# A change to a kernel

A Trainium2 kernel in raw Bass. Each change is traced through the code before it is run; then its result is given, and at the end why.

## The inputs

From the reference program:

~~~python
kernel_name = 'mk_gnn_ffn_d1_gnn_r8_d2da37'
~~~

The reference program's inputs, by name, type and shape:

~~~text
x: float32 [6250, 256]
src: int32 [200000]
dst: int32 [200000]
L0_gnn_W1: float32 [256, 256]
L0_gnn_b1: float32 [256]
L0_gnn_W2: float32 [256, 256]
L0_gnn_b2: float32 [256]
L0_gnn_W3: float32 [256, 256]
L0_gnn_b3: float32 [256]
L0_ffn_attention_mask: float32 [8, 1, 1, 512]
L0_ffn_wr: float32 [256, 1]
L0_ffn_br: float32 [1]
L0_ffn_w1: float32 [256, 1024]
L0_ffn_b1: float32 [1024]
L0_ffn_w2: float32 [1024, 256]
L0_ffn_b2: float32 [256]
~~~

## The kernel

This version passes the check below. Parts that the changes do not touch are left out, as marked.

~~~python
from contextlib import ExitStack
import numpy as np
import concourse.bass as bass
from concourse import mybir
ALU = mybir.AluOpType
ACT = mybir.ActivationFunctionType
AX = mybir.AxisListType
F32 = mybir.dt.float32
F16 = mybir.dt.float16
I32 = mybir.dt.int32
RED = bass.bass_isa.ReduceOp
P = 128
D = 256
HALVES = D // P
N = 6250
TILES = -(-N // P)
NP = TILES * P
LAST = N - (TILES - 1) * P
E = 200000
EJ = 13
ET = P * EJ
EFULL = E // (EJ * P)
EREST = E - EFULL * EJ * P
W = 16
HW = W // 2
WB = HW * TILES
WC = 2 * WB
WINDOWS = NP // W
WP = 98
WG = WINDOWS // WP
BLK = 448
BLOCKS = NP // BLK
PAIRS = BLOCKS // 2
BW = BLK // W
GW = P // W
HG = GW // 2
PT = 2
KC = 7
CHUNKS = TILES // KC
PAD = 8191
HID = 4 * D
HM = HID // P
KEEP = max(1, int(0.5 * N)) - 1
# ... lines 44 to 49 stand in the diff
def build(nc, x, src, dst, gw, gb, wr, br, w1, b1, w2, b2, out):
    ctx = ExitStack()
    with ctx:
        def sb(name, shape, dt):
            return ctx.enter_context(nc.sbuf_tensor(name, shape, dt))
        def sem(name):
# ... lines 56 to 68 stand in the diff
        peaks = sb("peaks", [P, TILES], F32)
        route = sb("route", [P, TILES], F32)
        gw_sb = sb("gw_sb", [P, 3, HALVES, D], F32)
        gb_sb = sb("gb_sb", [P, 3, HALVES], F32)
        small = sb("small", [P, 64], F32)
        smalli = sb("smalli", [P, 8], I32)
        hh = big_a[:].bitcast(F16).rearrange("p (q n) -> p q n", q=2)
        blocks16 = [big_a[:].bitcast(F16)[:, 0:TILES * BLK].rearrange("p (s d) -> p s d", s=TILES),
                    big_b[:].rearrange("p (s d) -> p s d", s=TILES)]
        chunk = big_b[:].rearrange("p (c k d) -> p c k d", c=CHUNKS, k=KC)
        nodes = big_a[:].rearrange("p (t d) -> p t d", t=TILES)
        c_init = sem("c_init")
        with nc.Block() as block:
            @block.gpsimd
            def _(pool):
                pool.memset(ident[:], 0.0).then_inc(c_init, 1)
                pool.wait_ge(c_init, 1)
                pool.affine_select(out=ident[:], in_=ident[:], compare_op=ALU.not_equal, fill=1.0, base=0,
                                   pattern=[[-1, P]], channel_multiplier=1).then_inc(c_init, 1)
            @block.vector
            def _(dve):
                dve.memset(ones[:], 1.0)
                dve.memset(ones16[:], 1.0)
            @block.sync
            def _(sp):
                s = sem("s_weights")
                for l in range(3):
                    sp.dma_start(gw_sb[:, l], gw[l].rearrange("(k p) n -> p k n", p=P)).then_inc(s, 16)
# ... lines 97 to 116 stand in the diff
        key_r = tmp[:, 3 * ET:4 * ET]
# ... lines 118 to 132 stand in the diff
        base_i = sb("base_i", [P, WINDOWS], I32)
        thr = sb("thr", [WP, 2, WG], F32)
        thr_i = sb("thr_i", [WP, 2, WG], I32)
        ends = sb("ends", [P, 2, EJ], F32)
        found = sb("found", [WP, 2, WG], F32)
        table = sb("table", [WP, WG, 2], I32)
        ranges = sb("ranges", [1, 2 * WINDOWS], I32)
        zeros16 = sb("zeros16", [P, BLK], F16)
        place = sb("place", [P, 2 * P - W], F16)
# ... lines 142 to 148 stand in the diff
            with nc.Block() as block:
                @block.gpsimd
                def _(pool):
                    pool.iota(iota_i, pattern=[[1, ET]], base=0, channel_multiplier=0).then_inc(e_pool, 1)
                    pool.iota(base_i[:], pattern=[[1, WINDOWS]], base=0, channel_multiplier=0).then_inc(e_pool, 1)
                    pool.iota(thr_i[:, 0, :], pattern=[[W, WG]], base=0, channel_multiplier=W * WG).then_inc(e_pool, 1)
                    pool.iota(thr_i[:, 1, :], pattern=[[W, WG]], base=W, channel_multiplier=W * WG).then_inc(e_pool, 1)
                    pool.memset(place[:], 0.0).then_inc(e_pool, 1)
# ... lines 157 to 162 stand in the diff
                    for h in range(2):
                        pool.affine_select(out=spread[0:W, h], in_=spread[0:W, h], compare_op=ALU.not_equal, fill=1.0,
                                           base=TILES - HW * h * TILES, pattern=[[-1, TILES + WB]],
                                           channel_multiplier=TILES).then_inc(e_pool, 1)
                @block.sync
                def _(sp):
                    sp.wait_ge(e_pad, 2)
                    rows = lambda a: a[0:EFULL * EJ * P].rearrange("(p e) -> p e", p=EFULL)
                    rest = lambda a: a[EFULL * EJ * P:E].rearrange("(p e) -> p e", p=1)
                    sp.dma_start(dst_i[0:EFULL, :], rows(dst)).then_inc(e_rows, 16)
                    sp.dma_start(dst_i[EFULL:EFULL + 1, 0:EREST], rest(dst)).then_inc(e_rows, 16)
                    sp.dma_start(src_i[0:EFULL, :], rows(src)).then_inc(e_rows, 16)
                    sp.dma_start(src_i[EFULL:EFULL + 1, 0:EREST], rest(src)).then_inc(e_rows, 16)
                    sp.wait_ge(e_ends, 2)
                    sp.dma_start(tile_ends.rearrange("a (p j) -> p a j", p=P), ends[:]).then_inc(e_rt, 16)
                    sp.wait_ge(e_rt, 16)
                    sp.dma_start(low_b, tile_ends[0:1, :].broadcast_to([P, ET])).then_inc(e_bc, 16)
                    sp.dma_start(high_b, tile_ends[1:2, :].broadcast_to([P, ET])).then_inc(e_bc, 16)
                    sp.wait_ge(e_table, 1)
                    sp.dma_start(ranges[0:1, :], table[:].rearrange("p g c -> p (g c)")).then_inc(e_tload, 16)
                    sp.wait_ge(e_tload, 16)
                @block.vector
                def _(dve):
                    n = [0]
                    def done(ins):
                        n[0] += 1
                        ins.then_inc(e_dve, 1)
                        dve.wait_ge(e_dve, n[0])
# ... lines 191 to 213 left out
                    for g in range(WG):
# ... lines 215 to 218 left out
                                                      ALU.is_lt, ALU.mult))
                        done(dve.tensor_reduce(found[:, 1, g:g + 1], scratch[0:WP], AX.X, ALU.max))
                    done(dve.tensor_scalar(found[:, 0, :], found[:, 0, :], -1.0, float(ET), ALU.mult, ALU.add))
# ... lines 222 to 227 stand in the diff
                        r, j0, k = g // 4, 4 * (g % 4), min(4, EJ - 4 * (g % 4))
                        rows = (key_r, slo_r)[r]
                        if g == 0:
                            pe.wait_ge(e_dve, 8)
                        if g == 4:
                            pe.wait_ge(e_dve, 10)
# ... lines 234 to 244 stand in the diff
        def load_ranges(e, group):
            regs = [e.alloc_register(f"range{i}_{nc.next_id()}") for i in range(2 * GW)]
            e.reg_load(regs, ranges[0:1, bass.ds(group * 2 * GW, 2 * GW)])
            return regs
        with nc.Block() as block:
            @block.vector
            def _(dve):
                item = dve.alloc_register("item")
                dve.reg_mov(item, 0)
                with dve.Fori(0, TILES) as group:
                    regs = load_ranges(dve, group)
                    dve.tensor_copy(own_base[:, 0], base[:, bass.ds(group * GW, GW)]).then_inc(based, 1)
                    dve.wait_ge(based, group + 1)
                    dve.sem_inc(passed, 1)
                    for u in range(GW):
                        with dve.Fori(regs[2 * u], regs[2 * u + 1], PT) as t:
                            t = in_table(dve, t)
                            for i in range(PT):
                                n = dve.snap(dve.snap(item) + (i + 1))
                                dve.wait_ge(used, n)
                                dve.tensor_scalar(olo[:, i * P:(i + 1) * P], iota16[:, 0:P],
                                                  slo_t[:, bass.ds(t + i, 1)], None, ALU.is_equal)
# ... lines 267 to 272 stand in the diff
            def _(pe):
                pe.sem_inc(used, PT)
                item = pe.alloc_register("pitem")
                pe.reg_mov(item, 0)
                def windows(group, regs, half):
                    for u in range(half * HG, half * HG + HG):
                        b = u % 2
                        own = pe.snap(group * -1 + TILES)
                        pe.wait_ge(evac, group * GW + u + 1)
# ... lines 282 to 285 left out
                        with pe.Fori(regs[2 * u], regs[2 * u + 1], PT) as t:
                            for i in range(PT):
                                n = pe.snap(pe.snap(item) + (i + 1))
                                pe.wait_ge(hot, n)
                                for h in range(2):
                                    mm = pe.matmul(pw[b][:, h, 0:WB], olo[:, i * P:(i + 1) * P],
                                                   ohi[:, i * WC + h * WB:i * WC + h * WB + WB], start=False,
                                                   stop=False, skip_group_check=True)
                                mm.then_inc(used, 1)
                            pe.reg_add(item, item, PT)
                        pe.matmul(pw[b][:, 1, 0:1], zeros16[:, 0:P], zeros16[:, 0:1], start=False, stop=True,
                                  skip_group_check=True).then_inc(win, 1)
                def start_degrees(b):
                    built, summed = pe.snap(b * BW + BW + 2), pe.snap(b + 2)
# ... lines 300 to 305 stand in the diff
                                       .rearrange("p o d -> p (o d)"), start=False, stop=False, skip_group_check=True)
# ... lines 307 to 312 stand in the diff
                        regs = load_ranges(pe, group)
# ... lines 314 to 483 stand in the diff
            return ctx.enter_context(nc.sbuf_tensor(f"{name}{l}", shape, F32))
        def ps(name):
            return ctx.enter_context(nc.psum_tensor(f"{name}{l}", [P, 512], F32))
        ap = [[ps(f"agg{par}_{f}_") for f in range(HALVES)] for par in range(2)]
        hp = [ps(f"next{i}_") for i in range(2)]
        tmp = sb("tmp", [P, HALVES, BLK])
        fresh = sb("fresh", [P, HALVES, 2 * BLK])
        a_in = [sem(f"a_in{l}_{k}") for k in range(CHUNKS)]
        a_used, a_passed, a_scaled, a_out = (sem(f"{n}{l}") for n in ("a_used", "a_passed", "a_scaled", "a_out"))
        g_mm, g_h, g_peak = (sem(f"{n}{l}") for n in ("g_product", "g_h", "g_peak"))
# ... lines 494 to 500 stand in the diff
            junk = sb("junk", [P, D])
            stats, aggr, rstd = sb("stats", [P, PT7, BN]), sb("aggr", [P, PT7, 2]), sb("rstd", [P, PT7])
            xn = sb("xn", [P, PT7, D])
            xt = sb("xt", [P, HALVES, PT7 * P])
            x_in, x_pad, wr_in, own, root, n_t, n_o, n_st, x_free = (sem(n) for n in (
                "x_in", "x_pad", "wr_in", "own", "root", "xn_turned", "xn_out", "xn_stored", "xt_free"))
        OWN = 4 * PT7 + 3
        with nc.Block() as block:
            @block.sync
            def _(sp):
                def fetch(b):
                    for k in range(CHUNKS):
                        if not isinstance(b, int) or b > 0:
                            sp.wait_ge(a_used, b * CHUNKS - CHUNKS + k + 1 if isinstance(b, int)
                                       else sp.snap(b * CHUNKS - CHUNKS + k + 1, min_val=1))
                            sp.sem_inc(a_passed, 1)
# ... lines 517 to 519 left out
                def store(p):
                    sp.wait_ge(n_o, p * PT7 + PT7 + 1)
                    sp.sem_inc(a_passed, 1)
                    sp.dma_start(turned_xn[bass.ds(p, 1)].rearrange("o p n -> (o p) n"),
                                 xt[:].rearrange("p f n -> p (f n)")).then_inc(n_st, 16)
# ... lines 525 to 530 stand in the diff
                else:
                    sp.sem_inc(x_free, 1)
                    sp.dma_start(wr_b[:], wr.rearrange("d o -> o d").broadcast_to([P, D])).then_inc(wr_in, 16)
                    sp.wait_ge(m_lo, len(PIECES))
                    full = (TILES - 1) * P
                    sp.dma_start(feat[:, 0:TILES - 1, :], x[0:full, :].rearrange("(t p) d -> p t d", p=P)).then_inc(x_in, 16)
                    sp.wait_ge(x_pad, 1)
                    sp.dma_start(feat[0:LAST, TILES - 1, :], x[full:N, :]).then_inc(x_in, 16)
# ... lines 539 to 548 left out
            def _(pe):
                pe.sem_inc(g_mm, 1)
                if last:
                    pe.sem_inc(n_t, 1)
                def aggregate(b, par, first=False):
                    pe.wait_ge(a_scaled, b * HALVES + 2)
                    for k in range(TILES):
# ... lines 556 to 562 stand in the diff
                                               chunk[:, k // KC, k % KC, :], start=(k == 0 and q == 0),
                                               stop=(k == TILES - 1 and q == 1))
                        if k % KC == KC - 1:
                            mm.then_inc(a_used, 1)
                def onward(p):
                    pe.wait_ge(a_out, p * 2 * HALVES + 2 * HALVES + HALVES)
# ... lines 569 to 602 left out
                    turn_xn(PAIRS - 2)
                onward(PAIRS - 1)
                if last:
# ... lines 606 to 613 stand in the diff
                dve.wait_ge(m_v, 3)
                dve.tensor_scalar(scale.bitcast(I32), expo, -1.0, float((127 + 127 + 13) << 23), ALU.mult,
# ... lines 616 to 626 stand in the diff
                if last:
                    dve.sem_inc(own, 1)
                    dve.wait_ge(m_lo, len(PIECES))
                    dve.memset(feat[:, TILES - 1, :], 0.0).then_inc(x_pad, 1)
                def scaled(b, par):
                    dve.wait_ge(a_used, b * CHUNKS + CHUNKS)
                    for f in range(HALVES):
                        dve.wait_ge(a_out, b * HALVES + f + 1)
                        dve.tensor_tensor(tmp[:, f], ap[par][f][:, 0:BLK], dinv_row[:, bass.ds(b * BLK, BLK)],
                                          ALU.mult).then_inc(a_scaled, 1)
# ... lines 637 to 690 left out
            @block.scalar
            def _(act):
                act.preload_act_table(ACT.Identity)
# ... lines 694 to 703 stand in the diff
                        act.wait_ge(a_scaled, b * HALVES + f + 1 + 2 * HALVES)
                        act.activation(fresh[:, f, par * BLK:(par + 1) * BLK], tmp[:, f],
                                       ACT.Identity if last else ACT.Relu, bias=gb_sb[:, l, f:f + 1],
                                       scale=unscale).then_inc(a_out, 1)
                def root_of(p):
                    act.wait_ge(own, p * OWN + 2 * PT7 + 1 + 1)
                    act.activation(rstd[:], rstd[:], ACT.Sqrt).then_inc(root, 1)
# ... lines 711 to 730 left out
                        root_of(p)
                out_block(BLOCKS - 1, 1, PAIRS - 1)
                if last:
# ... lines 734 to 743 stand in the diff
            return ctx.enter_context(nc.sbuf_tensor(name, shape, dt))
        free = big_b[:].bitcast(F32)
        w1_sb = sb("w1_sb", [P, HALVES, HID])
        w2_sb = free[:, 0:HM * D].rearrange("p (m n) -> p m n", m=HM)
        hid = free[:, HM * D:HM * D + HM * PT7 * P].rearrange("p (m n) -> p m n", m=HM)
        xt = big_a[:].rearrange("p (c f n) -> p c f n", c=PAIRS, f=HALVES)
        b2_b, b1_sb, br_b = sb("b2_b", [P, D]), sb("b1_sb", [P, HM]), sb("br_b", [P, 1])
        summed = sb("summed", [P, 2, D])
# ... lines 752 to 757 left out
        psz = [ctx.enter_context(nc.psum_tensor(f"fp{i}", [P, 512], F32)) for i in range(8)]
        count = psz[6]
        counts = psz[7]
        w_in, x_in, s_c, s_v, s_part, s_count, s_m = (sem(n) for n in (
            "weights_in", "xt_in", "constants", "choice_step", "partial_count", "count_ready", "ties_ready"))
# ... lines 763 to 766 left out
            def _(pool):
                pool.iota(token[:], pattern=[[P, TILES]], base=0, channel_multiplier=1).then_inc(s_c, 1)
                pool.memset(tri[:], 1.0).then_inc(s_c, 1)
                pool.wait_ge(s_c, 2)
                pool.affine_select(out=tri[:], in_=tri[:], compare_op=ALU.is_gt, fill=0.0, base=0,
                                   pattern=[[1, P]], channel_multiplier=-1).then_inc(s_c, 1)
# ... lines 773 to 798 left out
                def done(ins):
                    n[0] += 1
                    ins.then_inc(s_v, 1)
                    dve.wait_ge(s_v, n[0])
# ... lines 803 to 893 left out
            def _(act):
                act.preload_act_table(ACT.Gelu_apprx_tanh)
                act.wait_ge(w_in, 80)
                with act.Fori(0, PAIRS) as c:
                    for m in range(HM):
                        for g in range(2):
                            r = (2 * m + g) % 4
                            act.wait_ge(h_mm, c * 2 * HM + 2 * m + g + 1)
                            if m == 0 and g == 0:
                                act.wait_ge(y_mm, c * PT7 + 1)
                            act.activation(hid[:, m, g * BLK:(g + 1) * BLK], psz[r][:, 0:BLK], ACT.Gelu_apprx_tanh,
                                           bias=b1_sb[:, m:m + 1]).then_inc(h_act, 1)
# ... lines 906 to 921 left out
~~~

## The check

Each version is built for the chip and then run in the instruction-level simulator with its race detector on. The run must end, and the outputs must be finite and agree with the reference within bounds. A version can fail by a data race, a semaphore race, a deadlock, NaN or inf, wrong values, a read of memory that it has not written, or a refusal by the build. The simulator fills memory that was never written with NaN and refuses most reads of bytes that still belong to an earlier tile.

## Change 1, to the kernel above

~~~diff
--- before.py
+++ after.py
@@ -44,6 +44,7 @@
 ASCALE = 0.25
 EPS = 1e-5
 BN = 6
+LAG = 2
 PT7 = 2 * BLK // P
 PIECES = (0, 1, 3, 7, 14, 21, 28, 35, 42)
 CHOICE_STEPS = 6 + 1 + 31 * 3 + 1
@@ -56,13 +57,16 @@
             return ctx.enter_context(nc.semaphore(name))
         adj = nc.dram_tensor("adj", (BLOCKS, P, TILES * BLK), F16, kind="Internal").ap()
         tile_ends = nc.dram_tensor("tile_ends", (2, ET), F32, kind="Internal").ap()
+        roots = nc.dram_tensor("roots", (PAIRS + 1, 2 * BLK), F32, kind="Internal").ap()
         turned_xn = nc.dram_tensor("turned_xn", (PAIRS, P, 2 * BLK * HALVES), F32, kind="Internal").ap()
         big_a = sb("big_a", [P, TILES * D], F32)
         big_b = sb("big_b", [P, TILES * BLK], F16)
-        feat = sb("feat", [P, TILES, D], F32)
-        dinv_all = sb("dinv_all", [P, BLK + NP], F32)
-        dinv_row = dinv_all[:, BLK:BLK + NP]
-        dinv_col = sb("dinv_col", [P, TILES], F32)
+        feat_all = sb("feat", [P, LAG + TILES, D], F32)
+        feat = feat_all[:, LAG:LAG + TILES, :]
+        row_space = sb("row_space", [P, BLK + NP], F32)
+        dinv_row = row_space[:, 0:NP]
+        root_col = sb("root_col", [P, PT7 + TILES], F32)
+        dinv_col = root_col[:, PT7:PT7 + TILES]
         ident = sb("ident", [P, P], F32)
         ones = sb("ones", [P, P], F32)
         ones16 = sb("ones16", [P, P], F16)
@@ -97,20 +101,20 @@
                     with nc.allow_non_contiguous_dma(reason="a bias of 256 values"):
                         sp.dma_start(gb_sb[:, l], gb[l].rearrange("(k p) -> p k", p=P)).then_inc(s, 16)
                 sp.wait_ge(s, 96)
-        build_adjacency(nc, sem, src, dst, adj, tile_ends, big_a, big_b, dinv_all, dinv_col, feat, ident, ones16, blocks16)
-        project_input(nc, sem, x, nodes, feat, ident, gw_sb, dinv_all, dinv_col, peaks)
+        build_adjacency(nc, sem, src, dst, x, adj, tile_ends, roots, big_a, big_b, row_space, root_col, feat_all, ident,
+                        ones, ones16, gw_sb, small, blocks16)
         for l in range(3):
             layer(nc, sem, l, adj, feat, hh, chunk, dinv_row, dinv_col, gw_sb, gb_sb, small, smalli, peaks, ident,
-                  x, wr, route, turned_xn)
+                  roots, x, wr, route, turned_xn)
         finish(nc, sem, feat, big_a, big_b, ones, small, smalli, route, turned_xn, br, w1, b1, w2, b2, out)
-def build_adjacency(nc, sem, src, dst, adj, tile_ends, big_a, big_b, dinv_all, dinv_col, feat, ident, ones16, blocks16):
+def build_adjacency(nc, sem, src, dst, x, adj, tile_ends, roots, big_a, big_b, row_space, root_col, feat_all, ident,
+                    ones, ones16, gw_sb, small, blocks16):
     with ExitStack() as ctx:
         def sb(name, shape, dt):
             return ctx.enter_context(nc.sbuf_tensor(name, shape, dt))
         def ps(name, shape, dt):
             return ctx.enter_context(nc.psum_tensor(name, shape, dt))
-        dinv_row = dinv_all[:, BLK:BLK + NP]
-        tmp = feat[:].rearrange("p t d -> p (t d)")
+        tmp = feat_all[:].rearrange("p t d -> p (t d)")
         dst_i = tmp[:, 0:ET].bitcast(I32)
         src_i = tmp[:, ET:2 * ET].bitcast(I32)
         dst_f = tmp[:, 2 * ET:3 * ET]
@@ -118,15 +122,25 @@
         slo_r = tmp[:, 4 * ET:5 * ET]
         low_b = tmp[:, 5 * ET:6 * ET]
         high_b = tmp[:, 6 * ET:7 * ET]
-        iota_i = dinv_row[:, 0:ET].bitcast(I32)
-        up = dinv_row[:, ET:2 * ET]
-        down = dinv_row[:, 2 * ET:3 * ET]
-        key_t = tmp[:, 0:ET]
-        slo_t = tmp[:, ET:2 * ET]
-        slots = PT
-        ohi = tmp[:, 2 * ET:2 * ET + slots * WC // 2].bitcast(F16)
-        olo = tmp[:, 2 * ET + slots * WC // 2:2 * ET + slots * (WC + P) // 2].bitcast(F16)
-        scratch = big_a[:, 0:ET]
+        spare = lambda i: big_a[:, i * ET:(i + 1) * ET]
+        scratch, iota_i, up, down = spare(0), spare(1).bitcast(I32), spare(2), spare(3)
+        at = [0]
+        def space(n):
+            at[0] += n
+            return row_space[:, at[0] - n:at[0]]
+        key_t = space(ET)
+        slo_t = space(ET)
+        ohi = space(PT * WC // 2).bitcast(F16)
+        olo = space(PT * P // 2).bitcast(F16)
+        xs = space(PT7 * D).rearrange("p (t d) -> p t d", t=PT7)
+        normed = space(D)
+        turned = space(D)
+        root_pair = sb("root_pair", [P, 2 * BLK], F32)
+        moments = sb("moments", [P, 4], F32)
+        junk = sb("junk", [P, D], F32)
+        total, minus_mean, spread_of, rstd = (moments[:, i:i + 1] for i in range(4))
+        eps_sb = sb("eps", [P, 1], F32)
+        absw = sb("absw", [P, HALVES, D], F32)
         iota16 = sb("iota16", [P, WC], F16)
         base = sb("base", [P, WINDOWS], F32)
         own_base = sb("own_base", [P, 2, GW], F32)
@@ -142,7 +156,7 @@
         spread = sb("spread", [P, 2, TILES + WB], F16)
         e_pad, e_rows, e_dve, e_pool, e_ends, e_rt, e_tr = (sem(n) for n in (
             "e_pad", "e_rows", "e_dve", "e_pool", "e_ends", "e_roundtrip", "e_transposed"))
-        e_zero = sem("e_zero")
+        e_zero, e_colsum = sem("e_zero"), sem("e_colsum")
         e_bc, e_table, e_tload = sem("e_bc"), sem("e_table"), sem("e_tload")
         with ExitStack() as c2:
             tp = [c2.enter_context(nc.psum_tensor(f"tp{i}", [P, 4, P], F32)) for i in range(8)]
@@ -157,6 +171,10 @@
                     pool.memset(spread[:], 0.0).then_inc(e_pool, 1)
                     pool.memset(zeros16[:], 0.0).then_inc(e_pool, 1)
                     pool.memset(big_b[:].bitcast(F32), 0.0).then_inc(e_zero, 1)
+                    pool.memset(xs, 0.0).then_inc(e_zero, 1)
+                    pool.memset(normed, 0.0).then_inc(e_zero, 1)
+                    pool.memset(root_pair[:], 0.0).then_inc(e_zero, 1)
+                    pool.memset(eps_sb[:], EPS).then_inc(e_zero, 1)
                     pool.wait_ge(e_pool, 7)
                     pool.affine_select(out=place[0:W], in_=place[0:W], compare_op=ALU.not_equal, fill=1.0,
                                        base=P - W, pattern=[[-1, 2 * P - W]], channel_multiplier=1).then_inc(e_pool, 1)
@@ -222,6 +240,10 @@
                     done(dve.scalar_tensor_tensor(found[:, 1, :], found[:, 0, :], 1.0, found[:, 1, :], ALU.add, ALU.max))
                     done(dve.tensor_copy(table[:, :, 0], found[:, 0, :]))
                     dve.tensor_copy(table[:, :, 1], found[:, 1, :]).then_inc(e_table, 1)
+                    done(dve.scalar_tensor_tensor(absw[:], gw_sb[:, 0], -1.0, gw_sb[:, 0], ALU.mult, ALU.max))
+                    dve.wait_ge(e_colsum, 1)
+                    done(dve.tensor_reduce(small[:, 1:2], tp[0][:, 0:2, :].rearrange("p k n -> p (k n)"), AX.X, ALU.max))
+                    done(dve.tensor_scalar(small[:, 1:2], small[:, 1:2], 1.01 * D ** 0.5, None, ALU.mult))
                 @block.tensor
                 def _(pe):
                     for g in range(8):
@@ -234,11 +256,19 @@
                         for j in range(k):
                             mm = pe.transpose(tp[g][:, j, :], rows[:, (j0 + j) * P:(j0 + j + 1) * P], ident[:])
                         mm.then_inc(e_tr, 1)
+                    pe.wait_ge(e_dve, 12 + 8 + 4 * WG)
+                    for f in range(HALVES):
+                        mm = pe.matmul(tp[0][:, 0:2, :].rearrange("p k n -> p (k n)"), ones[:], absw[:, f], start=f == 0,
+                                       stop=f == HALVES - 1)
+                    mm.then_inc(e_colsum, 1)
         pw = [ps(f"pw{i}", [P, 2, 512], F32) for i in range(2)]
-        pd = ps("pd", [P, 512], F32)
+        pd, pc, px, ph = (ps(n, [P, 512], F32) for n in ("degrees", "roots_by_node", "turned_x", "product"))
         hot, used, win, evac, passed, deg, degout, free, based = (sem(n) for n in (
             "hot", "used", "win", "evac", "passed", "deg", "degout", "free", "based"))
-        stored = sem("stored")
+        stored, x_in, x_tail, cols, cols_out, root_free = (sem(n) for n in (
+            "stored", "x_tiles_in", "x_tail", "cols", "cols_out", "root_free"))
+        moment, l_root, l_cent, l_rec, l_n, l_t, l_o, l_mm, l_h = (sem(n) for n in (
+            "moment", "l_root", "l_centred", "l_reciprocal", "l_normed", "l_turned", "l_stationary", "l_product", "l_h"))
         def in_table(e, t):
             return nc.s_assert_within(t, 0, ET - PT, skip_runtime_bounds_check_because=
                                       "ranges hold edge tiles up to the first of padding only, far from the table's end")
@@ -267,6 +297,8 @@
                                 dve.tensor_scalar(ohi[:, i * WC:(i + 1) * WC], iota16[:], key_t[:, bass.ds(t + i, 1)],
                                                   own_base[:, 0, u:u + 1], ALU.subtract, ALU.is_equal).then_inc(hot, 1)
                             dve.reg_add(item, item, PT)
+                    dve.wait_ge(l_root, group + 1)
+                    dve.reciprocal(rstd, rstd).then_inc(l_rec, 1)
                     dve.wait_ge(hot, dve.snap(item))
                     dve.sem_inc(passed, 1)
             @block.tensor
@@ -300,6 +332,23 @@
                     pe.wait_ge(evac, built)
                     pe.wait_ge(degout, summed)
                     pe.matmul(pd[:, 0:BLK], zeros16[:, 0:P], zeros16[:], start=True, stop=False, skip_group_check=True)
+                def by_node():
+                    for i in range(PT7):
+                        mm = pe.matmul(pc[:, i:i + 1], root_pair[:, i * P:(i + 1) * P], ident[:, 0:1], start=True,
+                                       stop=True, skip_group_check=True)
+                    mm.then_inc(cols, 1)
+                def turn(g):
+                    pe.wait_ge(l_n, g + 1)
+                    for f in range(HALVES):
+                        mm = pe.transpose(px[:, f * P:(f + 1) * P], normed[:, f * P:(f + 1) * P], ident[:])
+                    mm.then_inc(l_t, 1)
+                def product(g):
+                    pe.wait_ge(l_o, g + 1)
+                    pe.wait_ge(l_h, g + 1)
+                    for f in range(HALVES):
+                        mm = pe.matmul(ph[:, 0:D], turned[:, f * P:(f + 1) * P], gw_sb[:, 0, f, :], start=f == 0,
+                                       stop=f == HALVES - 1)
+                    mm.then_inc(l_mm, 1)
                 def degrees(par, k0):
                     for k in range(KC):
                         mm = pe.matmul(pd[:, 0:BLK], ones16[:], blocks16[par][:, bass.ds(k0 * KC + k, 1), :]
@@ -307,6 +356,8 @@
                     mm.then_inc(deg, 1)
                 pe.wait_ge(e_zero, 1)
                 pe.matmul(pd[:, 0:BLK], zeros16[:, 0:P], zeros16[:], start=True, stop=False, skip_group_check=True)
+                pe.matmul(ph[:, 0:D], zeros16[:, 0:P], zeros16[:, 0:D], start=True, stop=True).then_inc(l_mm, 1)
+                extra = (turn, product)
                 with pe.Fori(0, PAIRS) as pair:
                     with pe.Fori(0, KC // 2) as g:
                         group = pe.snap(pair * KC + g)
@@ -314,170 +365,155 @@
                         for half in range(2):
                             windows(group, regs, half)
                             degrees(1, g * 2 + half)
+                            extra[half](group)
                     group = pe.snap(pair * KC + KC // 2)
                     regs = load_ranges(pe, group)
                     windows(group, regs, 0)
                     degrees(1, KC - 1)
+                    turn(group)
                     start_degrees(pe.snap(pair * 2))
+                    by_node()
                     windows(group, regs, 1)
                     degrees(0, 0)
+                    product(group)
                     with pe.Fori(0, KC // 2) as g:
                         group = pe.snap(pair * KC + KC // 2 + 1 + g)
                         regs = load_ranges(pe, group)
                         for half in range(2):
                             windows(group, regs, half)
                             degrees(0, g * 2 + 1 + half)
+                            extra[half](group)
                     start_degrees(pe.snap(pair * 2 + 1))
                 with pe.Fori(0, CHUNKS) as q:
                     degrees(1, q)
+                turn(TILES)
+                product(TILES)
+                pe.wait_ge(degout, BLOCKS + 2)
+                by_node()
             @block.scalar
             def _(act):
                 act.sem_inc(evac, 2)
                 act.sem_inc(degout, 1)
+                act.sem_inc(l_n, 1)
                 act.preload_act_table(ACT.Sqrt)
+                def out_windows(par, column, window):
+                    for u in range(HG):
+                        act.wait_ge(win, window + (u + 1))
+                        act.activation(blocks16[par][:, :, bass.ds(column + u * W, W)]
+                                       .rearrange("p s (h d) -> p s h d", h=2),
+                                       pw[u % 2][:, :, 0:WB].rearrange("p h (d s) -> p s h d", s=TILES), ACT.Copy,
+                                       scale=ASCALE).then_inc(evac, 1)
+                def out_product(g):
+                    act.wait_ge(l_mm, g + 1)
+                    act.activation(feat_all[:, bass.ds(g, 1), :].rearrange("p o d -> p (o d)"), ph[:, 0:D],
+                                   ACT.Copy).then_inc(l_h, 1)
+                def deviation(g, pair, i):
+                    first = g * 3 + 1
+                    act.wait_ge(x_in, pair * 16 + 16)
+                    act.activation(junk[:], xs[:, bass.ds(i, 1), :].rearrange("p o d -> p (o d)"), ACT.Copy,
+                                   accum_out=total).then_inc(moment, 1)
+                    act.wait_ge(moment, first)
+                    act.activation(minus_mean, total, ACT.Copy, scale=-1.0 / D).then_inc(moment, 1)
+                    act.wait_ge(moment, first + 1)
+                    act.sem_inc(passed, 1)
+                    act.activation(junk[:], xs[:, bass.ds(i, 1), :].rearrange("p o d -> p (o d)"), ACT.Square,
+                                   bias=minus_mean, accum_out=spread_of).then_inc(moment, 1)
+                    act.wait_ge(moment, first + 2)
+                    act.activation(rstd, spread_of, ACT.Sqrt, bias=eps_sb[:], scale=1.0 / D).then_inc(l_root, 1)
+                def norm(g, i):
+                    act.activation(junk[:], xs[:, bass.ds(i, 1), :].rearrange("p o d -> p (o d)"), ACT.Identity,
+                                   bias=minus_mean).then_inc(l_cent, 1)
+                    act.wait_ge(l_cent, g + 1)
+                    act.wait_ge(l_rec, g + 1)
+                    act.activation(normed, junk[:], ACT.Copy, scale=rstd).then_inc(l_n, 1)
+                def put(g):
+                    act.wait_ge(l_t, g + 1)
+                    act.activation(turned, px[:, 0:D], ACT.Copy).then_inc(l_o, 1)
+                def half0(par, column, group, pair, i):
+                    out_product(group)
+                    out_windows(par, column, group * GW)
+                    deviation(group, pair, i)
+                def half1(par, column, group, i):
+                    put(group)
+                    out_windows(par, column, group * GW + HG)
+                    norm(group, i)
+                def out_degrees(b, half):
+                    act.wait_ge(deg, b * CHUNKS + CHUNKS)
+                    act.activation(root_pair[:, half * BLK:(half + 1) * BLK], pd[:, 0:BLK], ACT.Sqrt,
+                                   scale=1.0 / ASCALE).then_inc(degout, 1)
+                def out_by_node(pair):
+                    act.wait_ge(cols, pair + 1)
+                    act.activation(root_col[:, bass.ds(pair * PT7, PT7)], pc[:, 0:PT7], ACT.Copy).then_inc(cols_out, 1)
+                def begin(b):
+                    act.wait_ge(free, b + 1)
+                    act.sem_inc(passed, 1)
                 with act.Fori(0, PAIRS) as pair:
-                    for par in range(2):
-                        b = act.snap(pair * 2 + par)
-                        act.wait_ge(free, b + 1)
-                        act.sem_inc(passed, 1)
-                        with act.Fori(0, BW // 2) as q:
-                            for u in range(2):
-                                act.wait_ge(win, b * BW + q * 2 + u + 1)
-                                act.activation(
-                                    blocks16[par][:, :, bass.ds(q * 2 * W + u * W, W)]
-                                    .rearrange("p s (h d) -> p s h d", h=2),
-                                    pw[u][:, :, 0:WB].rearrange("p h (d s) -> p s h d", s=TILES), ACT.Copy,
-                                    scale=ASCALE).then_inc(evac, 1)
-                        act.wait_ge(deg, b * CHUNKS + CHUNKS)
-                        act.activation(dinv_all[:, bass.ds(b * BLK, BLK)], pd[:, 0:BLK], ACT.Sqrt,
-                                       scale=1.0 / ASCALE).then_inc(degout, 1)
-                act.wait_ge(deg, BLOCKS * CHUNKS + CHUNKS)
-                act.activation(dinv_all[:, NP:NP + BLK], pd[:, 0:BLK], ACT.Sqrt, scale=1.0 / ASCALE)
+                    begin(act.snap(pair * 2))
+                    with act.Fori(0, KC // 2) as g:
+                        group = act.snap(pair * KC + g)
+                        half0(0, g * P, group, pair, g)
+                        half1(0, g * P + HG * W, group, g)
+                    group = act.snap(pair * KC + KC // 2)
+                    half0(0, (KC // 2) * P, group, pair, KC // 2)
+                    out_degrees(act.snap(pair * 2), 1)
+                    begin(act.snap(pair * 2 + 1))
+                    half1(1, 0, group, KC // 2)
+                    out_by_node(pair)
+                    with act.Fori(0, KC // 2) as g:
+                        group = act.snap(pair * KC + KC // 2 + 1 + g)
+                        half0(1, g * P + HG * W, group, pair, g + (KC // 2 + 1))
+                        half1(1, g * P + 2 * HG * W, group, g + (KC // 2 + 1))
+                    act.wait_ge(root_free, pair + 1)
+                    act.sem_inc(passed, 1)
+                    out_degrees(act.snap(pair * 2 + 1), 0)
+                out_product(TILES)
+                put(TILES)
+                out_degrees(BLOCKS, 1)
+                out_product(TILES + 1)
+                out_by_node(PAIRS)
             @block.sync
             def _(sp):
                 sp.sem_inc(free, 2)
-                with sp.Fori(0, PAIRS) as pair:
-                    for par in range(2):
-                        b = sp.snap(pair * 2 + par)
-                        sp.wait_ge(evac, sp.snap(b * BW + BW + 2))
-                        sp.sem_inc(passed, 1)
-                        sp.dma_start(adj[bass.ds(b, 1)].rearrange("o p n -> (o p) n"),
-                                     blocks16[par].rearrange("p s d -> p (s d)")).then_inc(stored, 16)
-                        sp.wait_ge(stored, sp.snap(b * 16 + 16))
-                        sp.sem_inc(free, 1)
-def project_input(nc, sem, x, nodes, feat, ident, gw_sb, dinv_all, dinv_col, peaks):
-    with ExitStack() as ctx:
-        def sb(name, shape):
-            return ctx.enter_context(nc.sbuf_tensor(name, shape, F32))
-        stats = sb("stats", [P, TILES, BN])
-        aggr = sb("aggr", [P, TILES, 2])
-        mean = sb("mean", [P, TILES])
-        rstd = sb("rstd", [P, TILES])
-        normed = sb("normed", [P, 2, D])
-        turned = sb("turned_x", [P, 2, D])
-        tp = [ctx.enter_context(nc.psum_tensor(f"xt{i}", [P, 512], F32)) for i in range(2)]
-        hp = [ctx.enter_context(nc.psum_tensor(f"xh{i}", [P, 512], F32)) for i in range(2)]
-        l_x = [sem(f"l_x{c}") for c in range(PAIRS)]
-        l_pad, l_deg, l_st, l_root, l_dve, l_n, l_t, l_o, l_mm, l_h, l_peak = (sem(n) for n in (
-            "l_pad", "l_deg", "l_stats", "l_root", "l_dve", "l_normed", "l_turned", "l_stationary", "l_product", "l_h",
-            "l_peak"))
-        dinv_row = dinv_all[:, BLK:BLK + NP]
-        full = (TILES - 1) * P
-        with nc.Block() as block:
-            @block.sync
-            def _(sp):
-                for c in range(PAIRS):
-                    t0, t1 = c * PT7, min(c * PT7 + PT7, TILES - 1)
-                    sp.dma_start(nodes[:, t0:t1, :], x[t0 * P:t1 * P, :].rearrange("(t p) d -> p t d", p=P)).then_inc(l_x[c], 16)
-                sp.wait_ge(l_pad, 1)
-                sp.dma_start(nodes[0:LAST, TILES - 1, :], x[full:N, :]).then_inc(l_x[PAIRS - 1], 16)
-            @block.vector
-            def _(dve):
-                dve.memset(nodes[:, TILES - 1, :], 0.0).then_inc(l_pad, 1)
-                prod = feat[:].rearrange("p t d -> p (t d)")[:, 0:NP].rearrange("p (t c) -> p t c", t=TILES)
-                dve.tensor_tensor(prod, dinv_row.rearrange("p (t c) -> p t c", t=TILES),
-                                  ident[:].unsqueeze(1).broadcast_to([P, TILES, P]), ALU.mult).then_inc(l_deg, 1)
-                dve.wait_ge(l_deg, 1)
-                dve.tensor_reduce(dinv_col[:], prod, AX.X, ALU.add).then_inc(l_deg, 1)
-                dve.wait_ge(l_deg, 2)
-                dve.reciprocal(dinv_col[:], dinv_col[:]).then_inc(l_deg, 1)
-                for c in range(PAIRS):
-                    dve.wait_ge(l_x[c], 16 if c < PAIRS - 1 else 32)
-                    with dve.Fori(c * PT7, c * PT7 + PT7) as t:
-                        dve.bn_stats(stats[:, bass.ds(t, 1), :].rearrange("p o s -> p (o s)"),
-                                     nodes[:, bass.ds(t, 1), :].rearrange("p o d -> p (o d)")).then_inc(l_st, 1)
-                dve.wait_ge(l_st, TILES)
-                for t in range(TILES):
-                    dve.bn_aggr(aggr[:, t, :], stats[:, t, :]).then_inc(l_st, 1)
-                dve.wait_ge(l_st, 2 * TILES)
-                dve.tensor_copy(mean[:], aggr[:, :, 0]).then_inc(l_dve, 1)
-                dve.tensor_scalar(rstd[:], aggr[:, :, 1], EPS, None, ALU.add).then_inc(l_dve, 1)
-                dve.wait_ge(l_root, 1)
-                dve.reciprocal(rstd[:], rstd[:]).then_inc(l_dve, 1)
-                dve.wait_ge(l_dve, 3)
-                def norm(t, u):
-                    dve.wait_ge(l_t, t + 1)
-                    dve.tensor_scalar(normed[:, u], nodes[:, bass.ds(t, 1), :].rearrange("p o d -> p (o d)"),
-                                      mean[:, bass.ds(t, 1)], rstd[:, bass.ds(t, 1)], ALU.subtract,
-                                      ALU.mult).then_inc(l_n, 1)
-                def peak(t, u):
-                    dve.wait_ge(l_mm, t + 3)
-                    dve.tensor_reduce(peaks[:, bass.ds(t, 1)], hp[u][:, 0:D], AX.X, ALU.max,
-                                      apply_absolute_value=True).then_inc(l_peak, 1)
-                norm(0, 0)
-                with dve.Fori(0, TILES // 2) as q:
-                    for u in range(2):
-                        norm(dve.snap(q * 2 + u + 1), 1 - u)
-                        peak(dve.snap(q * 2 + u), u)
-                peak(TILES - 1, 0)
-                dve.reciprocal(dinv_row, dinv_row)
-            @block.tensor
-            def _(pe):
-                pe.sem_inc(l_t, 2)
-                pe.sem_inc(l_mm, 2)
-                def turn(t, u):
-                    pe.wait_ge(l_n, t + 1)
-                    pe.wait_ge(l_o, t + 1)
-                    for f in range(HALVES):
-                        mm = pe.transpose(tp[u][:, f * P:(f + 1) * P], normed[:, u, f * P:(f + 1) * P], ident[:])
-                    mm.then_inc(l_t, 1)
-                def product(t, u):
-                    pe.wait_ge(l_o, t + 3)
-                    pe.wait_ge(l_h, t + 1)
-                    for f in range(HALVES):
-                        mm = pe.matmul(hp[u][:, 0:D], turned[:, u, f * P:(f + 1) * P], gw_sb[:, 0, f, :],
-                                       start=f == 0, stop=f == HALVES - 1)
-                    mm.then_inc(l_mm, 1)
-                turn(0, 0)
-                with pe.Fori(0, TILES // 2) as q:
-                    for u in range(2):
-                        turn(pe.snap(q * 2 + u + 1), 1 - u)
-                        product(pe.snap(q * 2 + u), u)
-                product(TILES - 1, 0)
-            @block.scalar
-            def _(act):
-                act.sem_inc(l_o, 2)
-                act.sem_inc(l_h, 2)
-                act.wait_ge(l_dve, 2)
-                act.activation(rstd[:], rstd[:], ACT.Sqrt).then_inc(l_root, 1)
-                act.preload_act_table(ACT.Identity)
-                act.wait_ge(l_deg, 3)
-                def put(t, u):
-                    act.wait_ge(l_t, t + 3)
-                    act.wait_ge(l_mm, t + 1)
-                    act.activation(turned[:, u], tp[u][:, 0:D], ACT.Copy).then_inc(l_o, 1)
-                def drain(t, u):
-                    act.wait_ge(l_peak, t + 1)
-                    act.activation(feat[:, bass.ds(t, 1), :].rearrange("p o d -> p (o d)"), hp[u][:, 0:D], ACT.Copy,
-                                   scale=dinv_col[:, bass.ds(t, 1)]).then_inc(l_h, 1)
-                put(0, 0)
-                with act.Fori(0, TILES // 2) as q:
-                    for u in range(2):
-                        put(act.snap(q * 2 + u + 1), 1 - u)
-                        drain(act.snap(q * 2 + u), u)
-                drain(TILES - 1, 0)
+                def load_x(pair):
+                    sp.wait_ge(l_n, pair * PT7 + 1)
+                    sp.sem_inc(passed, 1)
+                    if isinstance(pair, int) and pair == PAIRS - 1:
+                        sp.dma_start(xs[0:LAST, PT7 - 1, :], x[(TILES - 1) * P:N, :]).then_inc(x_tail, 16)
+                        sp.wait_ge(x_tail, 16)
+                        sp.dma_start(xs[:, 0:PT7 - 1, :], x[(TILES - PT7) * P:(TILES - 1) * P, :]
+                                     .rearrange("(t p) d -> p t d", p=P)).then_inc(x_in, 16)
+                    else:
+                        sp.dma_start(xs, x[bass.ds(pair * PT7 * P, PT7 * P), :]
+                                     .rearrange("(t p) d -> p t d", p=P)).then_inc(x_in, 16)
+                def store(b, n):
+                    sp.wait_ge(evac, b * BW + (BW + 2))
+                    sp.sem_inc(passed, 1)
+                    sp.dma_start(adj[bass.ds(b, 1)].rearrange("o p n -> (o p) n"),
+                                 blocks16[n // 2].rearrange("p s d -> p (s d)")).then_inc(stored, 16)
+                def freed(pair, n):
+                    sp.wait_ge(stored, pair * 48 + (n * 16 + 16))
+                def store_roots(pair, summed):
+                    sp.wait_ge(degout, summed)
+                    sp.sem_inc(passed, 1)
+                    sp.dma_start(roots[bass.ds(pair, 1), :], root_pair[0:1, :]).then_inc(stored, 16)
+                def blocks_of(pair):
+                    load_x(pair)
+                    store(pair * 2, 0)
+                    freed(pair, 0)
+                    sp.sem_inc(free, 1)
+                    store_roots(pair, pair * 2 + 2)
+                    freed(pair, 1)
+                    sp.sem_inc(root_free, 1)
+                    store(pair * 2 + 1, 2)
+                    freed(pair, 2)
+                    sp.sem_inc(free, 1)
+                with sp.Fori(0, PAIRS - 1) as pair:
+                    blocks_of(pair)
+                blocks_of(PAIRS - 1)
+                store_roots(PAIRS, BLOCKS + 2)
+                freed(PAIRS, 0)
 def layer(nc, sem, l, adj, feat, hh, chunk, dinv_row, dinv_col, gw_sb, gb_sb, small, smalli, peaks, ident,
-          x=None, wr=None, route=None, turned_xn=None):
+          roots, x, wr, route, turned_xn):
     last = l == 2
     with ExitStack() as ctx:
         def sb(name, shape):
@@ -494,7 +530,10 @@
         m_v, m_p, m_hi, m_lo = (sem(f"{n}{l}") for n in ("m_max", "m_all", "m_hi", "m_lo"))
         pmax, amax, scale, unscale = (small[:, i:i + 1] for i in range(4))
         expo = smalli[:, 0:1]
-        h32 = feat[:].rearrange("p t d -> p (t d)")
+        h32 = feat.rearrange("p t d -> p (t d)")
+        if l == 0:
+            factor = sb("factor", [P, TILES])
+            d_row, d_col = sem("d_row"), sem("d_col")
         if last:
             xp = [ps(f"turn{i}_") for i in range(2)]
             wr_b = sb("wr_b", [P, D])
@@ -525,6 +564,9 @@
                     sp.wait_ge(n_st, p * 16 + 16)
                     sp.sem_inc(x_free, 1)
                 fetch(0)
+                if l == 0:
+                    sp.dma_start(dinv_row, roots[1:PAIRS + 1, :].rearrange("(o q) n -> o (q n)", o=1)
+                                 .broadcast_to([P, NP])).then_inc(d_row, 16)
                 if not last:
                     with sp.Fori(1, BLOCKS) as b:
                         fetch(b)
@@ -556,7 +598,8 @@
                         if k % KC == 0:
                             pe.wait_ge(a_in[k // KC], b * 16 + 16)
                         if first and k in PIECES:
-                            pe.wait_ge(m_lo, PIECES.index(k) + 1)
+                            i = PIECES.index(k) + 1
+                            pe.wait_ge(m_lo, (PIECES + (TILES,))[i] if l == 0 else i)
                         for f in range(HALVES):
                             for q in range(2):
                                 mm = pe.matmul(ap[par][f][:, 0:BLK], hh[:, q, k * D + f * P:k * D + (f + 1) * P],
@@ -606,8 +649,14 @@
                     turn_xn(PAIRS - 1)
             @block.vector
             def _(dve):
-                dve.tensor_reduce(pmax, peaks[:], AX.X, ALU.max).then_inc(m_v, 1)
-                dve.wait_ge(m_p, 1)
+                if l == 0:
+                    dve.reciprocal(dinv_col, dinv_col).then_inc(d_col, 1)
+                    dve.wait_ge(d_col, 1)
+                if l == 0:
+                    dve.sem_inc(m_v, 1)
+                else:
+                    dve.tensor_reduce(pmax, peaks[:], AX.X, ALU.max).then_inc(m_v, 1)
+                    dve.wait_ge(m_p, 1)
                 dve.tensor_scalar(amax, amax, 2.0 ** -90, None, ALU.max).then_inc(m_v, 1)
                 dve.wait_ge(m_v, 2)
                 dve.tensor_scalar(expo, amax.bitcast(I32), 0x7F800000, None, ALU.bitwise_and).then_inc(m_v, 1)
@@ -616,11 +665,25 @@
                                   ALU.add).then_inc(m_v, 1)
                 dve.tensor_scalar(unscale, expo.bitcast(F32), 2.0 ** -13 / ASCALE, None, ALU.mult).then_inc(m_v, 1)
                 dve.wait_ge(m_v, 5)
-                for i, t0 in enumerate(PIECES):
-                    dve.wait_ge(m_hi, i + 1)
-                    s = slice(t0 * D, (PIECES + (TILES,))[i + 1] * D)
-                    dve.scalar_tensor_tensor(hh[:, 1, s], h32[:, s], scale, hh[:, 0, s], ALU.mult,
-                                             ALU.subtract).then_inc(m_lo, 1)
+                if l == 0:
+                    dve.tensor_scalar(factor[:], dinv_col, scale, None, ALU.mult).then_inc(m_v, 1)
+                    dve.wait_ge(m_v, 6)
+                    with dve.Fori(0, PAIRS) as q:
+                        for i in range(PT7):
+                            t = dve.snap(q * PT7 + i)
+                            dve.wait_ge(m_hi, t + 1)
+                            dve.scalar_tensor_tensor(hh[:, 1, bass.ds(t * D, D)], h32[:, bass.ds(t * D, D)],
+                                                     factor[:, bass.ds(t, 1)], hh[:, 0, bass.ds(t * D, D)], ALU.mult,
+                                                     ALU.subtract).then_inc(m_lo, 1)
+                    dve.wait_ge(d_row, 16)
+                    dve.reciprocal(dinv_row, dinv_row).then_inc(d_col, 1)
+                    dve.wait_ge(d_col, 2)
+                else:
+                    for i, t0 in enumerate(PIECES):
+                        dve.wait_ge(m_hi, i + 1)
+                        s = slice(t0 * D, (PIECES + (TILES,))[i + 1] * D)
+                        dve.scalar_tensor_tensor(hh[:, 1, s], h32[:, s], scale, hh[:, 0, s], ALU.mult,
+                                                 ALU.subtract).then_inc(m_lo, 1)
                 dve.sem_inc(a_scaled, 2 * HALVES)
                 dve.sem_inc(g_h, 1)
                 dve.sem_inc(g_peak, 1)
@@ -694,10 +757,17 @@
                 act.sem_inc(a_out, HALVES)
                 if last:
                     act.sem_inc(n_o, 1)
-                act.wait_ge(m_v, 5)
-                for i, t0 in enumerate(PIECES):
-                    s = slice(t0 * D, (PIECES + (TILES,))[i + 1] * D)
-                    act.activation(hh[:, 0, s], h32[:, s], ACT.Copy, scale=scale).then_inc(m_hi, 1)
+                act.wait_ge(m_v, 6 if l == 0 else 5)
+                if l == 0:
+                    with act.Fori(0, PAIRS) as q:
+                        for i in range(PT7):
+                            t = act.snap(q * PT7 + i)
+                            act.activation(hh[:, 0, bass.ds(t * D, D)], h32[:, bass.ds(t * D, D)], ACT.Copy,
+                                           scale=factor[:, bass.ds(t, 1)]).then_inc(m_hi, 1)
+                else:
+                    for i, t0 in enumerate(PIECES):
+                        s = slice(t0 * D, (PIECES + (TILES,))[i + 1] * D)
+                        act.activation(hh[:, 0, s], h32[:, s], ACT.Copy, scale=scale).then_inc(m_hi, 1)
                 def out_block(b, par, pairs_done):
                     act.wait_ge(g_mm, pairs_done * PT7 + 1)
                     for f in range(HALVES):
@@ -734,10 +804,11 @@
                     xn_out(PAIRS - 2)
                     root_of(PAIRS - 1)
                     xn_out(PAIRS - 1)
-            @block.gpsimd
-            def _(pool):
-                pool.wait_ge(m_v, 1)
-                pool.partition_all_reduce(amax, pmax, P, RED.max).then_inc(m_p, 1)
+            if l > 0:
+                @block.gpsimd
+                def _(pool):
+                    pool.wait_ge(m_v, 1)
+                    pool.partition_all_reduce(amax, pmax, P, RED.max).then_inc(m_p, 1)
 def finish(nc, sem, nodes, big_a, big_b, ones, small, smalli, route, turned_xn, br, w1, b1, w2, b2, out):
     with ExitStack() as ctx:
         def sb(name, shape, dt=F32):
~~~

### Trace

1. Hunks in order.
- `LAG = 2`.
- `roots` in DRAM; `feat_all` (51 tiles); `row_space`; `root_col` (7+49 columns).
- Call signatures; `project_input` removed.
- `iota_i`, `up`, `down` move to `big_a`; `key_t`, `slo_t`, `ohi`, `olo`, `xs`, `normed`, `turned` go to `row_space`; new small tiles.
- `e_colsum`; four pool memsets on `e_zero`.
- DVE `absw` and bound into `small[:, 1:2]`; PE column-sum matmul into `tp[0]`.
- PSUM `pc`, `px`, `ph`; new semaphores.
- DVE reciprocal per group; PE `by_node`, `turn`, `product`; ACT and SP rewritten.
- Layer 0: `factor`, `d_row`, `d_col`, per-tile split; pool reduce only for `l > 0`.

2. Space views. ET = 1664. `row_space` takes 1664+1664+784+128+1792+256+256 = 6544 of 6720. `big_a` needs 4*1664 = 6656 of 12544. `tmp` reaches 7*1664 = 11648 of 13056. Everything fits.

3. SBUF in the last layer, bytes per partition: 50176+43904+52224+26880+224 = 173408; `ident`, `ones`, `ones16` 1280; `peaks`, `route` 392; `gw_sb` 6144; `gb_sb`, `small`, `smalli` 312: 181536. Layer 2 adds 3584+7168+1024+1024+252+7168+7168 = 27388: 208924. The Trainium skill leaves about 208 KiB = 212992 usable on trn2, so it fits.

4. PSUM: `pw` takes two banks twice, plus `pd`, `pc`, `px`, `ph`: eight. The eight `tp` banks belong to the closed `c2`.

5. Column sum. PE waits `e_dve, 12 + 8 + 4 * WG` = 36. Is 36 exactly the completion of `absw`? After the loop the printed calls are `tensor_scalar`, `scalar_tensor_tensor`, `tensor_copy`, `absw`: four counts. The existing PE wait of 10 puts at least ten counts before the second set of transposes. Four per loop trip gives 16. That makes 30, and the evacuations stand in lines 191 to 213, left out. Were they eight counted steps, 36 would come two early; the printed lines do not show how they count. This stays open. The bound itself is sound: `ones` sums |W| over partitions and halves, and a normalised row has entries no larger than sqrt(D).

6. Product pipeline. `l_n` starts at 1, `norm(g)` makes g+2. `turn(g)` needs g+1, so it turns tile g-1; `turn(0)` uses the memset zeros. `product(g)` needs `l_o` g+1 and `l_h` g+1. `l_mm` is 1 from the zero matmul, then g+2. `out_product(g)` waits g+1 and stores product g-1, tile g-2, at `feat_all[g]`: LAG is 2. Last: `out_product(50)` writes `feat_all[50]`, feat tile 48, with `l_mm` 51 supplied by `product(49)`.

7. Overwrites here. `normed` is rewritten after `put(g)` waited on `turn(g)`. `turned` is rewritten by `put(g)` after `out_product(g)` saw `product(g-1)`. `px` is rewritten by `turn(g)` after PE waited on `l_o` g in `product(g-1)`. `ph` is guarded by `l_h`.

8. Moments. `first = g * 3 + 1`; waits 3g+1, 3g+2, 3g+3 match three increments per group. `rstd` goes ACT (`l_root`) to DVE (`l_rec`) and back; ACT's next write follows its wait for `l_rec`. `junk` is reread only after `l_cent`. All operands here are in SBUF, which ACT and DVE both may use.

9. Can DVE's `wait_ge(l_root, group + 1)` lock? It comes after all one-hots of the group. Within the group ACT waits for `l_mm`, half 0's windows and `x_in` to reach it, and PE needs nothing of DVE group g+1. No cycle.

10. Columns: groups 0-2 fill 0..383 of block 0, group 3 half 0 fills 384..447, its half 1 fills 0..63 of block 1, and the last trip ends at 256+128+64 = 448. `start_degrees(0)` needs `evac` 30 = 2+28, met after group 3 half 0, and `degout` 2 = 1+1 from `out_degrees(0, 1)`, which waits `deg` 7 already posted by `degrees(1, 6)`.

11. Roots. Pair p's row holds blocks 2p-2 and 2p-1; row 0 is junk zeros, and layer 0 reads `roots[1:PAIRS + 1]`. `by_node` reads `root_pair` after `degout` 2p+2; ACT rewrites the first half only after `cols` p+1 and `root_free` p+1. `pc` is rewritten only after `degout` 2p+4, which ACT posts behind `out_by_node(p)`; the Trainium skill calls ACT's queue strict FIFO, and a completion-attached increment of a later ACT instruction on that queue therefore follows the earlier read as far as the page goes. Last: `degout` 16 = 1+15, and `cols` 8 = 7+1.

12. SP. `freed(p, n)` waits 48p+16, +32, +48, each store completed before the next. `begin(2)` needs `free` 3, posted after store 0; `begin(3)` needs 4, after store 1. `load_x(p)` waits `l_n` 7p+1, i.e. `norm(7p-1)` finished, so `xs` is free. Last `freed(7, 0)` = 352 = 21*16+16. No lock.

13. Last tile: rows 106..127 of `xs[:, 6]` keep the previous pair's values. They are finite, and padding sources carry no edges to real nodes, so real rows are untouched.

14. `e_zero` now reaches 5 while PE waits for 1. Can another memset meet it? The `big_b` memset is the first on `e_zero`, and these memsets stand in the block that is closed before the readers start. It closes.

15. Layer 0. `m_v`: `sem_inc` 1, then 2, 3, 4, 5, `factor` 6; ACT waits 6. `dinv_col` is inverted and awaited by `d_col` 1. PE at k=0 waits `m_lo` 1, at k=42 waits 49. `dinv_row` arrives by `d_row` 16, is inverted, and `d_col` 2 is awaited before `a_scaled` starts. Scaling once by `factor` replaces the removed dinv factor in `drain`.

16. Weighing. Every printed buffer and count closes; the riskiest new access is PE's read of `absw`, guarded by the literal 36, whose match depends on left-out lines. Were it early, the first failure would be a race on `absw`. On the printed lines the version is expected to pass, with the riskiest fully visible access, the `root_pair` overwrite, closed by `act.wait_ge(root_free, pair + 1)`.

Verdict before the run: it passes the check (chance of passing: 60 in 100).

### Result

The version failed with a data race.

~~~text
RaceCondition: Single-core race (core 0)
WRITE(absw) without proper synchronization with prior op READ(absw) which is PE instruction #27, but this WRITE is only synchronized with PE instructions through #26.
Prior Instruction I-254 :  PE Matmult wait:S[e_dve]>=36 out=[dt.float32@tp0_set:[[512, 128], [1, 256]]] in=[dt.float32@absw_set:[[512, 128], [1, 256]], dt.float32@ones_set:[[128, 128], [1, 128]]] start_tensor_calc=True stop_tensor_calc=False tile_size=(128, 128) tile_position=(0, 0) 
Current Instruction I-216 : DVE TensorScalarPtr out=[dt.float32@absw_set:[[512, 128], [1, 512]]] in=[dt.float32@gw_sb_set:[[1536, 128], [1, 512]], -1, dt.float32@gw_sb_set:[[1536, 128], [1, 512]]] op0=AluOpType.mult reverse0=False op1=AluOpType.max reverse1=False apply_transpose=False is_tensor_scalar_addr=False is_scalar_tensor_tensor=True is_tensor_tensor_scan=False negate_second_output=False  update:S[e_dve]++1
~~~

## Trying a fix

Step 5 left the count 36 open. The message settles it: the PE matmul I-254 waits for `e_dve` 36 and reads `absw`, yet the DVE write I-216 is ordered only behind PE instructions through #26, not the read, #27. `done` waits after each increment, so 36 was reached before `absw` was issued. The change's literal `12 + 8 + 4 * WG` is too small. From the second transposes' wait of 10, likely eight evacuations, 16 for the loop and four calls through `absw` give 38; lines 191 to 213 and 215 to 218 are left out, so even 38 is not certain. The repair needs a signal from the `absw` write itself: `e_colsum` 1 from DVE, then 2 from PE. A larger literal would be another guess.

~~~diff
--- before.py
+++ after.py
@@ -241,6 +241,7 @@
                     done(dve.tensor_copy(table[:, :, 0], found[:, 0, :]))
                     dve.tensor_copy(table[:, :, 1], found[:, 1, :]).then_inc(e_table, 1)
-                    done(dve.scalar_tensor_tensor(absw[:], gw_sb[:, 0], -1.0, gw_sb[:, 0], ALU.mult, ALU.max))
-                    dve.wait_ge(e_colsum, 1)
+                    dve.scalar_tensor_tensor(absw[:], gw_sb[:, 0], -1.0, gw_sb[:, 0], ALU.mult,
+                                             ALU.max).then_inc(e_colsum, 1)
+                    dve.wait_ge(e_colsum, 2)
                     done(dve.tensor_reduce(small[:, 1:2], tp[0][:, 0:2, :].rearrange("p k n -> p (k n)"), AX.X, ALU.max))
                     done(dve.tensor_scalar(small[:, 1:2], small[:, 1:2], 1.01 * D ** 0.5, None, ALU.mult))
@@ -257,5 +258,5 @@
                             mm = pe.transpose(tp[g][:, j, :], rows[:, (j0 + j) * P:(j0 + j + 1) * P], ident[:])
                         mm.then_inc(e_tr, 1)
-                    pe.wait_ge(e_dve, 12 + 8 + 4 * WG)
+                    pe.wait_ge(e_colsum, 1)
                     for f in range(HALVES):
                         mm = pe.matmul(tp[0][:, 0:2, :].rearrange("p k n -> p (k n)"), ones[:], absw[:, f], start=f == 0,
~~~

PE can now start only after the `absw` write has completed, whatever the left-out count. Its own increment follows that wait, so DVE's wait for 2 means that the sum is in `tp[0]`. Later `done` calls keep their order, because `n` and `e_dve` both lose one count. No space or semaphore is added. The evacuation of `tp[0]` likely precedes `absw` on DVE. The remaining risk is a later fault in the rewritten ACT, SP or layer code that this race hid. Chance of passing: 77 in 100.

The patched version passed the check.

The run passed, in the simulator and not on a chip. It confirms that a signal from the `absw` write itself orders the read, and the patch cures the fault without giving up an overlap that the change had. It does not confirm the count of 38, which rests on left-out lines. An evacuation of `tp[0]` by DVE can stand only in left-out lines before `absw`, since DVE's lines from `absw` to the end of that block are printed. No other printed wait sums `e_dve` in this way.

## Why change 1 failed

A wait for a count covers a write only if the count cannot be reached before that write completes. Before the change PE's waits on `e_dve` were 8 and 10, for `key_r` and `slo_r`, and `absw` did not exist. A chip could meet the fault: the Trainium skill's architecture page says that the engines synchronise only through semaphores and calls unsynchronised access a real hazard.

The trace in hindsight. Step 5 reached the right place and even stated the condition: "Were they eight counted steps, 36 would come two early". It then left the question open, and step 16 forecast a pass on "Every printed buffer and count closes", which the 36 contradicts. What went unchecked was the literal's own make-up. `12 + 8 + 4 * WG` names an eight beside `4 * WG`, and PE's eight groups each end in `mm.then_inc(e_tr, 1)`, which suggests eight evacuations. The remaining 12 would then have to cover the ten steps implied by `pe.wait_ge(e_dve, 10)` and the four printed after the loop, which make 14. That sum was available before the run, though the left-out lines kept it from being certain. The patched version does not depend on it.

Step 11 leans on ACT's queue order for the completion of an earlier `pc` read. No printed line waits for `cols_out`, the increment attached to that read; the same code stands in the patched version, which passed.

To carry over. When a new cross-engine wait uses a hand-summed count on a semaphore that another engine increments step by step, split the literal into its terms and recount them up to the producer, leaving out neighbours that increment a different semaphore. Where part of that count cannot be seen, attach a signal to the producer itself.
